# A change to a kernel

A Trainium2 kernel in raw Bass. Each change is traced through the code before it is run; then its result is given, and at the end why.

## The reference

~~~python
import numpy as np
import jax
import jax.numpy as jnp
def _softmax(x, axis=-1):
    return jax.nn.softmax(x, axis=axis)
def _gelu(x):
    return jax.nn.gelu(x, approximate=True)
def _silu(x):
    return jax.nn.silu(x)
def _sigmoid(x):
    return jax.nn.sigmoid(x)
def _layernorm(x, axis=-1, eps=1e-05):
    m = jnp.mean(x, axis=axis, keepdims=True)
    v = jnp.var(x, axis=axis, keepdims=True)
    return (x - m) / jnp.sqrt(v + eps)
def _scatter_add(tgt, idx, src, axis=0):
    return tgt.at[idx].add(src)
def _segment_sum(src, seg, n):
    return jax.ops.segment_sum(src, seg, n)
kernel_name = 'mk_adj_preln_d1_adj_r2_1dba7e'
def setup_inputs(seed: int=0):
    np.random.seed(seed)
    _w = jnp.asarray
    def _rec_inputs():
        import jax
        import jax.numpy as jnp
        _gk = jax.random.key(seed)
        x = -0.0002928 + 1 * jax.random.normal(jax.random.fold_in(_gk, 1), (4096, 256), jnp.float32)
        _a = jax.random.bernoulli(jax.random.fold_in(_gk, 2), 0.000488281, (4096, 4096))
        _a = jnp.logical_or(_a, jnp.swapaxes(_a, -1, -2))
        _a = jnp.logical_or(_a, jnp.eye(4096, dtype=bool))
        _af = _a.astype(jnp.float32)
        _af = _af * jax.random.uniform(jax.random.fold_in(_gk, 3), (4096, 4096), jnp.float32, 0.05, 1)
        adj = _af
        return (x, adj)
    x, adj = _rec_inputs()
    def _L0_gnn_setup():
        import jax, jax.numpy as jnp
        import numpy as np
        N = 4096
        DIN = 256
        DOUT = 256
        key = jax.random.key(seed)
        k1, k2, k3 = jax.random.split(key, 3)
        x = jax.random.normal(k1, (N, DIN), dtype=jnp.float32)
        adj = jax.random.uniform(k2, (N, N), dtype=jnp.float32)
        W = jax.random.normal(k3, (DIN, DOUT), dtype=jnp.float32) * (1.0 / np.sqrt(DIN))
        b = jnp.zeros((DOUT,), dtype=jnp.float32)
        return {'x': x, 'adj': adj, 'W': W, 'b': b}
    _L0_gnn_all = _L0_gnn_setup()
    _L0_gnn_in = {k: v for k, v in _L0_gnn_all.items() if k in ('W', 'b')}
    del _L0_gnn_all
    return {'x': x, 'adj': adj, 'L0_gnn_W': _L0_gnn_in['W'], 'L0_gnn_b': _L0_gnn_in['b']}
def reference(x, adj, L0_gnn_W, L0_gnn_b):
    import jax
    import jax.numpy as jnp
    def _L0_gnn_ref(x, adj, W, b):
        import jax, jax.numpy as jnp
        import numpy as np
        N = 4096
        DIN = 256
        DOUT = 256
        rowsum = adj.sum(axis=1)
        d_inv_sqrt = jnp.where(rowsum > 0, rowsum ** (-0.5), 0.0)
        normalized_adj = d_inv_sqrt[:, None] * adj * d_inv_sqrt[None, :]
        support = normalized_adj @ x
        out = support @ W + b
        return jax.nn.relu(out)
    h = jnp.maximum(_layernorm(x, axis=-1), 0.0)
    x = x + _L0_gnn_ref(h, adj, L0_gnn_W, L0_gnn_b)
    return x
_drawn_inputs = setup_inputs
def setup_inputs(seed=0):
    import zlib
    import numpy as np
    out = dict(_drawn_inputs(seed))
    spreads = {'L0_gnn_b': (0.0, 0.1)}
    factors = {}
    for name, (base, spread) in spreads.items():
        noise = np.random.default_rng([zlib.crc32(name.encode()), seed]).standard_normal(out[name].shape)
        drawn = base * np.exp(spread * noise) if base else spread * noise
        out[name] = jnp.asarray(drawn.astype(out[name].dtype))
    for name, factor in factors.items():
        out[name] = (out[name] * factor).astype(out[name].dtype)
    return out
~~~

## The kernel

This version passes the check below.

~~~python
from contextlib import ExitStack
import numpy as np
import concourse.bass as bass
from concourse import mybir
ALU = mybir.AluOpType
ACT = mybir.ActivationFunctionType
AX = mybir.AxisListType
F32 = mybir.dt.float32
BF16 = mybir.dt.bfloat16
F32R = mybir.dt.float32r
P = 128
QN = 4
R = 32
BANK = 512
DMA = 16
EPS = 1e-5
TINY = float(np.finfo(np.float32).tiny)
def at_least(eng, sem, value):
    if not isinstance(value, int) or value > 0:
        eng.wait_ge(sem, value)
def build(nc, x, adj, w, b, out):
    N, D = x.shape
    SPAN = N // QN
    NT = SPAN // R
    TG = 4
    NS = NT // TG
    GW = TG * R
    KD = D // P
    XP = 4
    XT = NT // XP
    AR = 4
    RING = 4
    SUMMED = 5
    WHOLE = 3
    QA = QN - 1
    TAKEN = 2
    FIRST_TAKES = 2
    SPLIT = 1
    BUSY = 4
    D_AT = 2
    LAG = 4
    adj_rows = adj.rearrange("(q t r) c -> t r q c", q=QN, r=R)
    x_rows = x.rearrange("(q t r) f -> q r t f", q=QN, r=R)
    out_rows = out.rearrange("(q t r) f -> t q r f", q=QN, r=R)
    def left_groups(T):
        return TG * (T * (T - 1) // 2 + T)
    def left_end(n):
        T, s = divmod(n, TG)
        return left_groups(T) + (s + 1) * T
    PAIRS = TG * (NS - 1) // 2
    def pair(u):
        i, s = divmod(u, TG)
        if i < NS // 2 - 1:
            return (NS - 2 - i, s), (i, s)
        return (i, 2 * s), (i, 2 * s + 1)
    def right_groups(u):
        return left_groups(NS) + NS * u
    def place(k):
        if k < TG:
            return NT - TG + k
        T, s = pair((k - TG) // 2)[k % 2]
        return TG * T + s
    def group_end(k):
        if k < TG:
            return left_groups(NS) - TG + k + 1
        u = (k - TG) // 2
        return right_groups(u + 1) if k % 2 else right_groups(u) + NS - 1 - pair(u)[0][0]
    def finished(groups):
        return sum(group_end(k) + LAG <= groups for k in range(NT)) if groups > left_groups(NS) else 0
    with ExitStack() as ctx:
        def sb(name, shape, dt=F32):
            return ctx.enter_context(nc.sbuf_tensor(name, shape, dt))
        def ps(name, shape):
            return ctx.enter_context(nc.psum_tensor(name, shape, F32))
        def sem(name):
            return ctx.enter_context(nc.semaphore(name))
        w_sb = sb("w_sb", [P, KD, D])
        b_sb = sb("b_sb", [P, D])
        ident = sb("ident", [P, P])
        same_r = sb("same_r", [P, P])
        own_q = sb("own_q", [P, QN])
        minus_half = sb("minus_half", [P, XT])
        stats = sb("stats", [P, NT, 6])
        mean2 = sb("mean2", [P, XT])
        mean_dif = sb("mean_dif", [P, XT])
        mean_dif2 = sb("mean_dif2", [P, XT])
        m2 = sb("m2", [P, XT])
        m2_eps = sb("m2_eps", [P, XT])
        mean = sb("mean", [P, NT])
        var = sb("var", [P, NT])
        rstd = sb("rstd", [P, NT])
        natural = [sb(f"natural{s}", [P, QN, SPAN]) for s in range(TG)]
        diag = [sb(f"diag{s}", [P, TG, P]) for s in range(TG)]
        at = [sb(f"at{k}", [P, TG, P]) for k in range(RING)]
        hi = [sb(f"hi{k}", [P, TG, P], F32R) for k in range(RING)]
        lo = [sb(f"lo{k}", [P, TG, P], F32R) for k in range(RING)]
        part_sum = sb("part_sum", [P, NT, QN])
        own_part = sb("own_part", [P, QN])
        row_sum = sb("row_sum", [P, 1])
        row_safe = [sb(f"row_safe{e}", [P, 1]) for e in range(2)]
        row_pos = [sb(f"row_pos{e}", [P, 1]) for e in range(2)]
        row_pow = [sb(f"row_pow{e}", [P, 1]) for e in range(2)]
        d = sb("d", [P, NT])
        G = sb("G", [P, NT, 2, D], F32R)
        acc = sb("acc", [P, NT, D])
        x_again = sb("x_again", [P, TG, D])
        result = [sb(f"result{s}", [P, D]) for s in range(TG)]
        def half(k, i):
            return at[k][:, 2 * i:2 * i + 2, :].rearrange("p t r -> p (t r)")
        centred = [half(j // 2, j % 2) for j in range(AR)]
        hT = [half(2 + j // 2, j % 2) for j in range(AR)]
        hi_total, total = w_sb[:, 0, :], w_sb[:, 1, :]
        junk = [x_again[:, 2 * i:2 * i + 2, :].rearrange("p s f -> p (s f)").bitcast(BF16) for i in range(2)]
        bank = ps("bank", [P, TG, BANK])
        ps_hT = [ps(f"ps_hT{j}", [P, BANK]) for j in range(AR)]
        ps_sum = ps_hT
        x_landed = [sem(f"x_landed{c}") for c in range(XP)]
        x_again_landed = [sem(f"x_again_landed{s}") for s in range(TG)]
        w_landed = sem("w_landed")
        b_landed = sem("b_landed")
        consts_made = sem("consts_made")
        stats_made = sem("stats_made")
        rstd_ready = sem("rstd_ready")
        centred_ready = sem("centred_ready")
        hT_made = sem("hT_made")
        hT_ready = sem("hT_ready")
        hw_made = sem("hw_made")
        hw_ready = sem("hw_ready")
        hw_ready2 = sem("hw_ready2")
        natural_landed = [sem(f"natural_landed{s}") for s in range(TG)]
        quarter_summed = sem("quarter_summed")
        last_summed = sem("last_summed")
        diag_moved = sem("diag_moved")
        sum_made = sem("sum_made")
        own_summed = sem("own_summed")
        sum_ready = sem("sum_ready")
        pow_done = sem("pow_done")
        d_ready = sem("d_ready")
        G_ready = sem("G_ready")
        at_ready = sem("at_ready")
        hi_ready = sem("hi_ready")
        lo_ready = sem("lo_ready")
        lo_ready2 = sem("lo_ready2")
        group_used = sem("group_used")
        G_hi_made = sem("G_hi_made")
        hi_saved = sem("hi_saved")
        acc_saved = sem("acc_saved")
        hi_totalled = sem("hi_totalled")
        bank_taken = sem("bank_taken")
        biased_ready = sem("biased_ready")
        result_ready = sem("result_ready")
        stored = [sem(f"stored{s}") for s in range(TG)]
        pool_step = sem("pool_step")
        block = ctx.enter_context(nc.Block())
        def rows_of(eng, groups):
            if groups and 2 * groups % RING == 0:
                with eng.Fori(0, 2) as h:
                    for e in range(2):
                        yield 2 * h + e, e * groups
            else:
                for s in range(TG):
                    yield s, s * groups
        def at_free(k, i):
            return k - (2 * RING if i < TG else RING) + 1
        def right_part(slot, first, W):
            flat = natural[slot][:, :, :].rearrange("p q c -> p (q c)")
            return flat[:, first * QN * GW:(first + W) * QN * GW].rearrange("p (q c) -> p q c", q=QN)
        def looped_pairs(eng):
            for i in range(NS // 2):
                if i < NS // 2 - 1:
                    with eng.Fori(0, 2) as h:
                        for e in range(2):
                            yield TG * i + 2 * h + e, TG * i + e, e
                else:
                    for e in range(2):
                        yield TG * i + e, TG * i + e, e
        @block.sync
        def _(sp):
            for c in range(XP):
                for q in range(QN):
                    sp.dma_start(acc[q * R:(q + 1) * R, c * XT:(c + 1) * XT, :],
                                 x_rows[q, :, c * XT:(c + 1) * XT, :]).then_inc(x_landed[c], DMA)
                if c == 0:
                    sp.dma_start(w_sb[:, :, :], w.rearrange("(k p) n -> p k n", p=P)).then_inc(w_landed, DMA)
            for n in range(NT):
                s = n % TG
                if n >= TG:
                    sp.wait_ge(quarter_summed, QA * (n - TG + 1))
                    sp.wait_ge(last_summed, QA * (n - TG + 1))
                    sp.wait_ge(diag_moved, n - TG + 1)
                    if n >= 2 * TG:
                        sp.wait_ge(at_ready, left_end(n - TG) - TG * (n // TG - 1))
                for q in range(QN):
                    sp.dma_start(natural[s][q * R:(q + 1) * R, :, :],
                                 adj_rows[n, :, :, q * SPAN:(q + 1) * SPAN]).then_inc(natural_landed[s], DMA)
            sp.dma_start(b_sb[:, :], b.partition_broadcast(P)).then_inc(b_landed, DMA)
            def load_pair(u):
                first = 0
                for T, s in pair(u):
                    W = NS - 1 - T
                    for q in range(QN):
                        sp.dma_start(right_part(u % TG, first, W)[q * R:(q + 1) * R],
                                     adj_rows[TG * T + s, :, :, q * SPAN + GW * (T + 1):(q + 1) * SPAN]
                                     ).then_inc(natural_landed[u % TG], DMA)
                    first += W
            def load_x(k):
                for q in range(QN):
                    sp.dma_start(x_again[q * R:(q + 1) * R, k % TG, :], x_rows[q, :, place(k), :]).then_inc(
                        x_again_landed[k % TG], DMA)
            def store(k):
                sp.wait_ge(result_ready, k + 1)
                for q in range(QN):
                    sp.dma_start(out_rows[place(k), q], result[k % TG][q * R:(q + 1) * R, :]).then_inc(
                        stored[k % TG], DMA)
                if k + TG < NT:
                    load_x(k + TG)
            k = 0
            for u in range(PAIRS):
                free = left_end(NT - TG + u) if u < TG else right_groups(u - TG + 1)
                diagonal = NT - TG if u < TG else NT
                for k in range(k, finished(free - 1)):
                    store(k)
                k = finished(free - 1)
                if u < TG:
                    sp.wait_ge(quarter_summed, QA * (NT - TG + u + 1))
                    sp.wait_ge(last_summed, QA * (NT - TG + u + 1))
                    sp.wait_ge(diag_moved, NT - TG + u + 1)
                sp.wait_ge(at_ready, free - diagonal)
                load_pair(u)
                if u == 1:
                    sp.wait_ge(quarter_summed, QA * NT)
                    for f in range(TG):
                        load_x(f)
            for k in range(k, NT):
                store(k)
            for s in range(TG):
                sp.wait_ge(stored[s], QN * DMA * (NT // TG))
        @block.scalar
        def _(act):
            def sum_quarter(n, q):
                if q == 0:
                    act.wait_ge(natural_landed[n % TG], QN * DMA * (n // TG + 1))
                if q == 0:
                    at_least(act, quarter_summed, QA * n)
                elif q == 1:
                    at_least(act, last_summed, QA * min(n, WHOLE))
                else:
                    act.wait_ge(quarter_summed, QA * n + q - 1)
                nc.scalar.activation(junk[q % 2], natural[n % TG][:, q, :], ACT.Copy,
                                     accum_out=part_sum[:, n, q:q + 1]).then_inc(
                                         *((quarter_summed, 1) if q < QA else (last_summed, QA)))
            def take_hw(t):
                if t % XT == 0:
                    act.wait_ge(rstd_ready, t // XT + 1)
                act.wait_ge(hw_made, t + 1)
                nc.scalar.activation(acc[:, t, :], bank[:, t % AR, 0:D], ACT.Copy,
                                     scale=rstd[:, t:t + 1]).then_inc(hw_ready, 1)
            takes = [t for t in range(NT) if t % AR < TAKEN]
            def round_group(k, diagonal):
                act.wait_ge(at_ready, k - diagonal + 1)
                at_least(act, group_used, k - RING + 1)
                nc.scalar.copy(hi[k % RING][:, :, :], at[k % RING][:, :, :]).then_inc(hi_ready, 1)
            def round_diag(k, n):
                act.wait_ge(diag_moved, n + 1)
                at_least(act, group_used, k - RING + 1)
                nc.scalar.copy(hi[k % RING][:, :, :], diag[n % TG][:, :, :]).then_inc(hi_ready, 1)
            for t in takes[:FIRST_TAKES]:
                take_hw(t)
            i = FIRST_TAKES
            for n in range(SUMMED):
                for q in range(QN if n < WHOLE else QA):
                    sum_quarter(n, q)
                    if i < len(takes):
                        take_hw(takes[i])
                    i += 1
            k = 0
            for n in range(NT):
                T, s = divmod(n, TG)
                if T >= 1:
                    act.wait_ge(group_used, left_groups(T) - TG + s + 1)
                    nc.scalar.copy(acc[:, n - TG, :], bank[:, s, 0:D]).then_inc(hi_saved, 1)
                quarters = list(range(QA)) if SUMMED <= n + 1 < NT else []
                for g in range(T):
                    round_group(k, TG * T)
                    k += 1
                    if T >= BUSY and quarters:
                        sum_quarter(n + 1, quarters.pop(0))
                if s == TG - 1:
                    for j in range(TG):
                        round_diag(k, TG * T + j)
                        k += 1
                for q in quarters:
                    sum_quarter(n + 1, q)
            for k in range(k, right_groups(PAIRS)):
                round_group(k, NT)
        @block.gpsimd
        def _(pool):
            step = [0]
            def then(ins):
                step[0] += 1
                ins.then_inc(pool_step, 1)
                pool.wait_ge(pool_step, step[0])
            then(nc.gpsimd.memset(minus_half[:, :], -0.5))
            then(nc.gpsimd.memset(ident[:, :], 0.0))
            then(nc.gpsimd.memset(same_r[:, :], 0.0))
            then(nc.gpsimd.memset(own_q[:, :], 0.0))
            then(nc.gpsimd.affine_select(out=ident[:, :], in_=ident[:, :], compare_op=ALU.not_equal, fill=1.0,
                                         base=0, pattern=[[-1, P]], channel_multiplier=1))
            for q in range(QN):
                v = same_r[:, :].rearrange("p (a r) -> p a r", a=QN)
                then(nc.gpsimd.affine_select(out=v, in_=v, compare_op=ALU.not_equal, fill=1.0,
                                             base=-q * R, pattern=[[0, QN], [-1, R]], channel_multiplier=1))
                then(nc.gpsimd.memset(own_q[q * R:(q + 1) * R, q:q + 1], 1.0))
            pool.sem_inc(consts_made, 1)
            def centre(i):
                for j in range(AR):
                    t = AR * i + j
                    at_least(pool, hT_made, t - AR + 1)
                    nc.gpsimd.tensor_scalar(centred[j], acc[:, t, :], mean[:, t:t + 1],
                                            0.0, ALU.subtract, ALU.max).then_inc(centred_ready, 1)
            for c in range(XP):
                tiles = slice(c * XT, (c + 1) * XT)
                st = stats[:, tiles, :]
                pool.wait_ge(stats_made, (c + 1) * XT)
                then(nc.gpsimd.tensor_tensor(out=mean2[:, :], in0=st[:, :, 1], in1=st[:, :, 4], op=ALU.add))
                then(nc.gpsimd.tensor_scalar(mean[:, tiles], mean2[:, :], 0.5, None, ALU.mult))
                centre(c * XT // AR)
                then(nc.gpsimd.tensor_tensor(out=mean_dif[:, :], in0=st[:, :, 1], in1=st[:, :, 4], op=ALU.subtract))
                nc.gpsimd.tensor_tensor(out=m2[:, :], in0=st[:, :, 2], in1=st[:, :, 5], op=ALU.add)
                then(nc.gpsimd.tensor_tensor(out=mean_dif2[:, :], in0=mean_dif[:, :], in1=mean_dif[:, :], op=ALU.mult))
                nc.gpsimd.tensor_scalar(m2_eps[:, :], m2[:, :], 1.0 / D, EPS, ALU.mult, ALU.add)
                then(nc.gpsimd.tensor_scalar(mean_dif2[:, :], mean_dif2[:, :], 0.25, None, ALU.mult))
                then(nc.gpsimd.tensor_tensor(out=var[:, tiles], in0=mean_dif2[:, :], in1=m2_eps[:, :], op=ALU.add))
                nc.gpsimd.tensor_tensor(out=rstd[:, tiles], in0=var[:, tiles],
                                        in1=minus_half[:, :], op=ALU.pow).then_inc(rstd_ready, 1)
                centre(c * XT // AR + 1)
            def subtract(k, slot, src):
                pool.wait_ge(hi_ready, k + 1)
                at_least(pool, group_used, k - RING + 1)
                nc.gpsimd.tensor_tensor(out=lo[slot][:, SPLIT:, :], in0=src[slot][:, SPLIT:, :],
                                        in1=hi[slot][:, SPLIT:, :].bitcast(F32),
                                        op=ALU.subtract).then_inc(lo_ready2, 1)
            for T in range(NS):
                for i, (s, j0) in enumerate(rows_of(pool, T)):
                    n = TG * T + s
                    for g in range(max(T, 1)):
                        if g < T:
                            subtract(left_groups(T) + s * T + g, (j0 + g) % RING, at)
                        if g == min(D_AT, max(T - 1, 0)):
                            at_least(pool, d_ready, n - 1)
                            pool.wait_ge(sum_ready, n + 1)
                            nc.gpsimd.tensor_tensor(out=row_pow[i % 2][:, :], in0=row_safe[i % 2][:, :],
                                                    in1=minus_half[:, 0:1], op=ALU.pow).then_inc(pow_done, 1)
                            pool.wait_ge(pow_done, n + 1)
                            nc.gpsimd.tensor_tensor(out=d[:, bass.ds(n, 1)], in0=row_pow[i % 2][:, :],
                                                    in1=row_pos[i % 2][:, :], op=ALU.mult).then_inc(d_ready, 1)
                for j in range(TG):
                    subtract(left_groups(T) + TG * T + j, j, diag)
            for u, _, _ in looped_pairs(pool):
                for j in range(NS):
                    subtract(right_groups(u) + j, j % RING, at)
        @block.vector
        def _(dve):
            def moments(i):
                for j in range(AR):
                    t = AR * i + j
                    nc.vector.bn_stats(stats[:, t, :], acc[:, t, :]).then_inc(stats_made, 1)
            def move_hT(i):
                for j in range(AR):
                    t = AR * i + j
                    dve.wait_ge(hT_made, t + 1)
                    at_least(dve, hw_made, t - AR + 1)
                    nc.vector.tensor_copy(hT[j], ps_hT[j][:, 0:D]).then_inc(hT_ready, 1)
            def move_diag(n):
                T, s = divmod(n, TG)
                dve.wait_ge(natural_landed[s], QN * DMA * (T + 1))
                if T >= 1:
                    dve.wait_ge(lo_ready, left_groups(T) - TG + s + 1)
                    dve.wait_ge(lo_ready2, left_groups(T) - TG + s + 1)
                nc.vector.transpose(diag[s][:, :, :].rearrange("p t (q r) -> p q t r", q=QN),
                                    natural[s][:, :, T * GW:(T + 1) * GW].rearrange("p q (t c) -> p q t c", c=R)
                                    ).then_inc(diag_moved, 1)
            def take_hw(i):
                for j in range(TAKEN, AR):
                    t = AR * i + j
                    dve.wait_ge(hw_made, t + 1)
                    nc.vector.tensor_scalar(acc[:, t, :], bank[:, j, 0:D], rstd[:, bass.ds(t, 1)], None,
                                            ALU.mult).then_inc(hw_ready2, 1)
            dve.wait_ge(x_landed[0], QN * DMA)
            moments(0)
            moments(1)
            dve.wait_ge(x_landed[1], QN * DMA)
            moments(2)
            move_hT(0)
            moments(3)
            move_hT(1)
            for c in range(1, XP):
                dve.wait_ge(rstd_ready, c)
                if c + 1 < XP:
                    dve.wait_ge(x_landed[c + 1], QN * DMA)
                with dve.Fori(c * XT // AR, (c + 1) * XT // AR) as i:
                    if c + 1 < XP:
                        moments(i + XT // AR)
                    take_hw(i - 2)
                    move_hT(i)
                move_diag(c - 1)
            dve.wait_ge(rstd_ready, XP)
            take_hw(NT // AR - 2)
            move_diag(TG - 1)
            def subtract(k, src=at):
                slot = k % RING
                dve.wait_ge(hi_ready, k + 1)
                at_least(dve, group_used, k - RING + 1)
                nc.vector.tensor_tensor(out=lo[slot][:, 0:SPLIT, :], in0=src[slot][:, 0:SPLIT, :],
                                        in1=hi[slot][:, 0:SPLIT, :].bitcast(F32),
                                        op=ALU.subtract).then_inc(lo_ready, 1)
            def move(k, i, src):
                at_least(dve, lo_ready, at_free(k, i))
                at_least(dve, lo_ready2, at_free(k, i))
                nc.vector.transpose(at[k % RING][:, :, :].rearrange("p t (q r) -> p q t r", q=QN),
                                    src.rearrange("p q (t c) -> p q t c", c=R)).then_inc(at_ready, 1)
            def row_sums(n):
                dve.wait_ge(sum_made, n + 1)
                at_least(dve, sum_ready, n)
                nc.vector.tensor_tensor_reduce(
                    out=own_part[:, :], in0=ps_sum[n if n < TG else n % 2][:, 0:QN], in1=own_q[:, :], scale=1.0,
                    scalar=0.0, op0=ALU.mult, op1=ALU.add,
                    accum_out=row_sum[:, :]).then_inc(own_summed, 1)
                dve.wait_ge(own_summed, n + 1)
                at_least(dve, d_ready, n - 1)
                nc.vector.tensor_scalar(row_safe[n % 2][:, :], row_sum[:, :], TINY, None, ALU.max)
                nc.vector.tensor_scalar(row_pos[n % 2][:, :], row_sum[:, :], 0.0, None,
                                        ALU.is_gt).then_inc(sum_ready, 1)
            dve.wait_ge(consts_made, 1)
            dve.wait_ge(last_summed, QA * WHOLE)
            def hw_made_by(n):
                dve.wait_ge(hw_ready, n // AR * TAKEN)
                dve.wait_ge(hw_ready2, n // AR * (AR - TAKEN))
            def sum_last(n):
                T, s = divmod(n, TG)
                dve.wait_ge(natural_landed[s], QN * DMA * (T + 1))
                nc.vector.tensor_reduce(out=part_sum[:, n, QA:QN], in_=natural[s][:, QA, :], op=ALU.add,
                                        axis=AX.X).then_inc(last_summed, QA)
            def make_G(n):
                dve.wait_ge(d_ready, n + 1)
                nc.vector.tensor_scalar(G[:, n, 0, :], acc[:, n, :], d[:, n:n + 1], None,
                                        ALU.mult).then_inc(G_hi_made, 1)
                dve.wait_ge(G_hi_made, n + 1)
                nc.vector.scalar_tensor_tensor(
                    out=G[:, n, 1, :], in0=acc[:, n, :], scalar=d[:, n:n + 1],
                    in1=G[:, n, 0, :].bitcast(F32), op0=ALU.mult, op1=ALU.subtract).then_inc(G_ready, 1)
            hw_made_by(TG)
            for n in range(TG):
                if n >= WHOLE:
                    sum_last(n)
                row_sums(n)
                if n > 0:
                    make_G(n - 1)
            make_G(TG - 1)
            take_hw(NT // AR - 1)
            hw_made_by(NT)
            k = 0
            for n in range(TG - 1, NT):
                T, s = divmod(n, TG)
                if T >= 1:
                    for g in range(T):
                        move(k, s * T + g, natural[s][:, :, g * GW:(g + 1) * GW])
                        if g == 0:
                            dve.wait_ge(hi_saved, n - TG + 1)
                            nc.vector.tensor_tensor(out=acc[:, n - TG, :], in0=acc[:, n - TG, :],
                                                    in1=bank[:, s, D:2 * D], op=ALU.add).then_inc(acc_saved, 1)
                        if g > 0:
                            subtract(k - 1)
                        k += 1
                        if g == min(D_AT, T - 1):
                            row_sums(n)
                    if T < BUSY or s == TG - 1:
                        subtract(k - 1)
                if n + 1 < NT and (s < TG - 1 or T >= BUSY):
                    sum_last(n + 1)
                if T >= BUSY and s < TG - 1:
                    subtract(k - 1)
                if s < TG - 1:
                    move_diag(n + 1)
                if T >= 1:
                    make_G(n)
                if s == TG - 1:
                    for j in range(TG):
                        subtract(k, diag)
                        k += 1
                    if n + 1 < NT:
                        if T < BUSY:
                            sum_last(n + 1)
                        move_diag(n + 1)
            def finish(k):
                t, s = place(k), k % TG
                dve.wait_ge(group_used, group_end(k))
                if k < TG:
                    nc.vector.tensor_copy(hi_total, bank[:, s, 0:D]).then_inc(hi_totalled, 1)
                else:
                    nc.vector.tensor_tensor(out=hi_total, in0=bank[:, s, 0:D], in1=acc[:, t, :],
                                            op=ALU.add).then_inc(hi_totalled, 1)
                dve.wait_ge(hi_totalled, k + 1)
                nc.vector.tensor_tensor(out=total, in0=bank[:, s, D:2 * D], in1=hi_total,
                                        op=ALU.add).then_inc(bank_taken, 1)
                dve.wait_ge(bank_taken, k + 1)
                at_least(dve, stored[s], QN * DMA * (k // TG))
                nc.vector.scalar_tensor_tensor(out=result[s][:, :], in0=total, scalar=d[:, t:t + 1],
                                               in1=b_sb[:, :], op0=ALU.mult, op1=ALU.add).then_inc(biased_ready, 1)
                dve.wait_ge(biased_ready, k + 1)
                dve.wait_ge(x_again_landed[s], QN * DMA * (k // TG + 1))
                nc.vector.scalar_tensor_tensor(out=result[s][:, :], in0=result[s][:, :], scalar=0.0,
                                               in1=x_again[:, s, :], op0=ALU.max, op1=ALU.add).then_inc(result_ready, 1)
            dve.wait_ge(acc_saved, NT - TG)
            dve.wait_ge(b_landed, DMA)
            for u in range(PAIRS):
                slot = u % TG
                dve.wait_ge(natural_landed[slot], QN * DMA * (NT // TG + 2 * (u // TG + 1)))
                first = 0
                for T, s in pair(u):
                    W = NS - 1 - T
                    for g in range(W):
                        move(k, k - left_groups(NS), right_part(slot, first, W)[:, :, g * GW:(g + 1) * GW])
                        if k > left_groups(NS):
                            subtract(k - 1)
                        k += 1
                        for f in range(finished(k - 1), finished(k)):
                            finish(f)
                    first += W
            subtract(k - 1)
            for f in range(finished(k), NT):
                finish(f)
        @block.tensor
        def _(pe):
            def transpose_rows(i):
                for j in range(AR):
                    t = AR * i + j
                    pe.wait_ge(centred_ready, t + 1)
                    at_least(pe, hT_ready, t - AR + 1)
                    for f in range(KD):
                        last = nc.tensor.transpose(ps_hT[j][:, f * P:(f + 1) * P], centred[j][:, f * P:(f + 1) * P],
                                                   ident[:, :])
                    last.then_inc(hT_made, 1)
            def project(i):
                for j in range(AR):
                    t = AR * i + j
                    pe.wait_ge(hT_ready, t + 1)
                    if j < TAKEN:
                        at_least(pe, hw_ready, (i - 1) * TAKEN + j + 1)
                    else:
                        at_least(pe, hw_ready2, (i - 1) * (AR - TAKEN) + j - TAKEN + 1)
                    for f in range(KD):
                        last = nc.tensor.matmul(bank[:, j, 0:D], hT[j][:, f * P:(f + 1) * P], w_sb[:, f, :],
                                                start=(f == 0), stop=(f == KD - 1))
                    last.then_inc(hw_made, 1)
            pe.wait_ge(consts_made, 1)
            pe.wait_ge(w_landed, DMA)
            transpose_rows(0)
            transpose_rows(1)
            project(0)
            with pe.Fori(1, NT // AR - 1) as i:
                transpose_rows(i + 1)
                project(i)
            def add_up(n, slot):
                pe.wait_ge(quarter_summed, QA * (n + 1))
                pe.wait_ge(last_summed, QA * (n + 1))
                nc.tensor.matmul(ps_sum[slot][:, 0:QN], same_r[:, :], part_sum[:, n, :],
                                 start=True, stop=True).then_inc(sum_made, 1)
            pe.wait_ge(hT_ready, NT)
            for n in range(WHOLE):
                add_up(n, n)
            project(NT // AR - 1)
            for n in range(WHOLE, TG):
                add_up(n, n)
            def multiply(k, slot, s, g, first, last):
                pe.wait_ge(hi_ready, k + 1)
                for j in range(TG):
                    nc.tensor.matmul(bank[:, s, :], hi[slot][:, j, :],
                                     G[:, g * TG + j, :, :].rearrange("p a f -> p (a f)"),
                                     start=(first and j == 0), stop=False)
                pe.wait_ge(lo_ready, k + 1)
                for j in range(TG):
                    if j == SPLIT:
                        pe.wait_ge(lo_ready2, k + 1)
                    mm = nc.tensor.matmul(bank[:, s, D:2 * D], lo[slot][:, j, :], G[:, g * TG + j, 0, :],
                                          start=False, stop=(last and j == TG - 1))
                mm.then_inc(group_used, 1)
            pe.wait_ge(hw_ready, NT // AR * TAKEN)
            pe.wait_ge(hw_ready2, NT // AR * (AR - TAKEN))
            for T in range(NS):
                for i, (s, j0) in enumerate(rows_of(pe, T) if T else ()):
                    n = TG * T + s
                    pe.wait_ge(own_summed, n - 1)
                    add_up(n, i % 2)
                    pe.wait_ge(acc_saved, n - TG + 1)
                    for g in range(T):
                        multiply(left_groups(T) + s * T + g, (j0 + g) % RING, s, g, g == 0, False)
                pe.wait_ge(G_ready, TG * (T + 1))
                for s in range(TG):
                    multiply(left_groups(T) + TG * T + s, s, s, T, T == 0, True)
            for u, static_u, e in looped_pairs(pe):
                j = 0
                for part, (T, _) in enumerate(pair(static_u)):
                    pe.wait_ge(bank_taken, 2 * u + part + 1)
                    for g in range(NS - 1 - T):
                        multiply(right_groups(u) + j, j % RING, 2 * e + part, T + 1 + g, g == 0, g == NS - 2 - T)
                        j += 1
INPUTS = ["x", "adj", "L0_gnn_W", "L0_gnn_b"]
def kernel(**inputs):
    import concourse.bacc as bacc
    from concourse.bass_utils import run_bass_kernel_spmd
    nc = bacc.Bacc("TRN2", target_bir_lowering=False, num_devices=1)
    arrays, args = {}, []
    for name in INPUTS:
        a = np.ascontiguousarray(inputs[name])
        arrays[f"in_{name}"] = a
        args.append(nc.dram_tensor(f"in_{name}", a.shape, mybir.dt.from_np(a.dtype), kind="ExternalInput").ap())
    out = nc.dram_tensor("out", arrays["in_x"].shape, F32, kind="ExternalOutput").ap()
    build(nc, *args, out)
    r = run_bass_kernel_spmd(nc, [arrays], core_ids=[0])
    return r.results[0]["out"]
~~~

## The check

Each version is built for the chip and then run in the instruction-level simulator with its race detector on. The run must end, and the outputs must be finite and agree with the reference within bounds. A version can fail by a data race, a semaphore race, a deadlock, NaN or inf, wrong values, a read of memory that it has not written, or a refusal by the build. The simulator fills memory that was never written with NaN and refuses most reads of bytes that still belong to an earlier tile.

## Change 1, to the kernel above

~~~diff
--- before.py
+++ after.py
@@ -33,8 +33,9 @@
     SUMMED = 5
     WHOLE = 3
     QA = QN - 1
-    TAKEN = 2
-    FIRST_TAKES = 2
+    CENTRED = 3
+    TAKEN = 3
+    FIRST_TAKES = 5
     SPLIT = 1
     BUSY = 4
     D_AT = 2
@@ -121,7 +122,9 @@
         consts_made = sem("consts_made")
         stats_made = sem("stats_made")
         rstd_ready = sem("rstd_ready")
+        mean_ready = sem("mean_ready")
         centred_ready = sem("centred_ready")
+        centred_ready2 = sem("centred_ready2")
         hT_made = sem("hT_made")
         hT_ready = sem("hT_ready")
         hw_made = sem("hw_made")
@@ -313,17 +316,18 @@
                 then(nc.gpsimd.memset(own_q[q * R:(q + 1) * R, q:q + 1], 1.0))
             pool.sem_inc(consts_made, 1)
             def centre(i):
-                for j in range(AR):
+                for j in range(CENTRED, AR):
                     t = AR * i + j
                     at_least(pool, hT_made, t - AR + 1)
                     nc.gpsimd.tensor_scalar(centred[j], acc[:, t, :], mean[:, t:t + 1],
-                                            0.0, ALU.subtract, ALU.max).then_inc(centred_ready, 1)
+                                            0.0, ALU.subtract, ALU.max).then_inc(centred_ready2, 1)
             for c in range(XP):
                 tiles = slice(c * XT, (c + 1) * XT)
                 st = stats[:, tiles, :]
                 pool.wait_ge(stats_made, (c + 1) * XT)
                 then(nc.gpsimd.tensor_tensor(out=mean2[:, :], in0=st[:, :, 1], in1=st[:, :, 4], op=ALU.add))
                 then(nc.gpsimd.tensor_scalar(mean[:, tiles], mean2[:, :], 0.5, None, ALU.mult))
+                pool.sem_inc(mean_ready, 1)
                 centre(c * XT // AR)
                 then(nc.gpsimd.tensor_tensor(out=mean_dif[:, :], in0=st[:, :, 1], in1=st[:, :, 4], op=ALU.subtract))
                 nc.gpsimd.tensor_tensor(out=m2[:, :], in0=st[:, :, 2], in1=st[:, :, 5], op=ALU.add)
@@ -365,6 +369,12 @@
                 for j in range(AR):
                     t = AR * i + j
                     nc.vector.bn_stats(stats[:, t, :], acc[:, t, :]).then_inc(stats_made, 1)
+            def centre(i):
+                for j in range(CENTRED):
+                    t = AR * i + j
+                    at_least(dve, hT_made, t - AR + 1)
+                    nc.vector.tensor_scalar(centred[j], acc[:, t, :], mean[:, bass.ds(t, 1)],
+                                            0.0, ALU.subtract, ALU.max).then_inc(centred_ready, 1)
             def move_hT(i):
                 for j in range(AR):
                     t = AR * i + j
@@ -391,21 +401,32 @@
             moments(1)
             dve.wait_ge(x_landed[1], QN * DMA)
             moments(2)
+            dve.wait_ge(mean_ready, 1)
+            centre(0)
+            centre(1)
+            moments(3)
             move_hT(0)
-            moments(3)
-            move_hT(1)
             for c in range(1, XP):
+                dve.wait_ge(mean_ready, c + 1)
                 dve.wait_ge(rstd_ready, c)
                 if c + 1 < XP:
                     dve.wait_ge(x_landed[c + 1], QN * DMA)
                 with dve.Fori(c * XT // AR, (c + 1) * XT // AR) as i:
+                    centre(i)
                     if c + 1 < XP:
                         moments(i + XT // AR)
-                    take_hw(i - 2)
-                    move_hT(i)
-                move_diag(c - 1)
+                    if c > 1:
+                        take_hw(i - 2)
+                    move_hT(i - 1)
+                if c == 1:
+                    take_hw(0)
+                    take_hw(1)
+                    move_diag(0)
+                    move_diag(1)
+            move_diag(2)
             dve.wait_ge(rstd_ready, XP)
             take_hw(NT // AR - 2)
+            move_hT(NT // AR - 1)
             move_diag(TG - 1)
             def subtract(k, src=at):
                 slot = k % RING
@@ -535,7 +556,10 @@
             def transpose_rows(i):
                 for j in range(AR):
                     t = AR * i + j
-                    pe.wait_ge(centred_ready, t + 1)
+                    if j < CENTRED:
+                        pe.wait_ge(centred_ready, i * CENTRED + j + 1)
+                    else:
+                        pe.wait_ge(centred_ready2, i * (AR - CENTRED) + j - CENTRED + 1)
                     at_least(pe, hT_ready, t - AR + 1)
                     for f in range(KD):
                         last = nc.tensor.transpose(ps_hT[j][:, f * P:(f + 1) * P], centred[j][:, f * P:(f + 1) * P],
~~~

### Trace

1. The diff, in order.
 - Constants: `TAKEN` 2→3, `FIRST_TAKES` 2→5, new `CENTRED = 3`. These set who drains `bank[:, j, 0:D]` and who writes `centred[j]` (halves of `at[0]`, `at[1]`).
 - Semaphores `mean_ready` and `centred_ready2` are new.
 - Pool `centre` does j=3 only and increments `centred_ready2`. `pool.sem_inc(mean_ready, 1)` follows the mean of each chunk.
 - Vector gains `centre(i)` for j=0..2, which reads `acc` and `mean`, writes `centred[j]` and increments `centred_ready`.
 - The Vector prologue and chunk loop are reordered: `centre(i)`, `moments`, `take_hw(i - 2)` only for `c > 1`, `move_hT(i - 1)`. After the c==1 loop come `take_hw(0)`, `take_hw(1)`, `move_diag(0)`, `move_diag(1)`. `move_diag(2)` and a last `move_hT(7)` follow.
 - PE `transpose_rows` waits on `centred_ready` or `centred_ready2`.
 Sizes in use: NT=32, AR=4, XT=8, XP=4, so i runs over 0..7.

2. New names. Does `mean` exist before Vector reads it? Pool writes it under `then(...)`, which waits `pool_step`, and only then runs `pool.sem_inc(mean_ready, 1)`. Vector waits `mean_ready` 1 before `centre(0)` and `centre(1)` (tiles 0..7), and `c + 1` before the loop of chunk c (tiles 8c..8c+7). The write has completed before the increment, so this closes. The operands are SBUF fp32 tiles and a [P,1] scalar, and `centred[j]` is a [P,256] half of `at`; VectorE may read and write all of them.

3. Counts in `transpose_rows`. For i=0, j=0..2 needs `centred_ready` 1,2,3, and j=3 needs `centred_ready2` 1. For i=1 the values are 4,5,6 and 2. For i=7 they are 22,23,24 and 8. Vector supplies 3 per i and Pool 1 per i, in the same order. The counts match.

4. Overwriting `centred[j]`. Vector `centre(i)` waits `at_least(dve, hT_made, t - AR + 1)`: t=4 needs 1, which means tile 0 has been transposed out of the same buffer. Pool keeps the same wait for j=3. Writer and reader are ordered.

5. Reading `acc` before it is overwritten. ScalarE `take_hw(t)` writes `acc[:, t, :]` after `hw_made` t+1. That follows the projection, which follows the transpose, which follows `centred_ready` for that tile, so Vector's read in `centre` has finished. The `bn_stats` read precedes `rstd_ready` through `stats_made`. This closes.

6. Vector prologue by hand. `moments(0)`, `moments(1)` give `stats_made` 8, so Pool can make the first means, and `mean_ready` reaches 1. `centre(0)` gives `centred_ready` 3. PE transposes tiles 0, 1, 2 with no `hT_ready` needed, giving `hT_made` 3; with Pool's tile 3 it is 4. `centre(1)` needs `hT_made` 1,2,3, which are available. `moments(3)` gives `stats_made` 16. `move_hT(0)` needs `hT_made` 1..4, and `hT_ready` becomes 4. The prologue runs through.

7. Chunk c=1, entry. `mean_ready` 2 requires Pool to finish its first chunk, whose `centre(1)` for t=7 needs `hT_made` 4: met. `rstd_ready` 1 comes before that centre. `x_landed[2]` is a DMA with no dependence. The loop is `Fori(2, 4)`, so i=2, then i=3.

8. Trip i=2. `centre(2)` has t=8,9,10 and needs `hT_made` 5,6,7. PE `transpose_rows(1)` needs `centred_ready` 4..6 (done), `centred_ready2` 2 (Pool) and `hT_ready` 1..4 (done), so `hT_made` reaches 8. `moments(4)` follows. With c=1, `take_hw` is skipped. `move_hT(1)` has t=4..7, needs `hT_made` 5..8 and `hw_made` 1..4. PE `project(0)` has i-1=-1: its values are (-1)*3+j+1 = -2,-1,0 for `hw_ready` and (-1)*1+3-3+1 = 0 for `hw_ready2`. `at_least` drops all four, so `hw_made` reaches 4. `move_hT(1)` completes and `hT_ready` is 8.

9. Trip i=3, first part. `centre(3)` has t=12,13,14 and needs `hT_made` 9,10,11. PE's loop at i=1 runs `transpose_rows(2)`: `centred_ready` 7,8,9 come from `centre(2)`, `centred_ready2` 3 from Pool in chunk 1 after `hT_made` 8, and `hT_ready` 5..8 is there. `hT_made` reaches 12. `moments(5)` has its data.

10. Trip i=3, last part: `move_hT(2)`, t=8..11. The line `at_least(dve, hw_made, t - AR + 1)` asks for 5,6,7,8. Can PE reach `hw_made` 8? That is tile t=7, in `project(1)` with j=3. For j=0..2 the wait is `hw_ready` ≥ (1-1)*3+j+1 = 1,2,3. ScalarE's first takes are t=0,1,2,4,5, so 3 arrives after `rstd_ready` 1 and `hw_made` 3. Tiles 4,5,6 are projected and `hw_made` is 7.

11. Tile 7. `project` takes the else branch with `hw_ready2, (i - 1) * (AR - TAKEN) + j - TAKEN + 1` = 0*1+3-3+1 = 1. Inside PE's `Fori` i is a register expression, so `at_least` emits the wait in any case; the needed value is 1. Who increments `hw_ready2`? Only Vector's `take_hw`, on `for j in range(TAKEN, AR)`, j=3. The first such call was `take_hw(i - 2)` at i=2 in the old loop, ahead of `move_hT(2)`. Now `if c > 1:` removes it for c=1, and `take_hw(0)` stands in `if c == 1:` after the loop has ended.

12. Could anything else release it? ScalarE increments `hw_ready`, not `hw_ready2`. Pool increments neither. Vector is in-order (the Trainium skill's TensorE page gives ACT and DVE strict FIFO queues), and the wait on `hw_made` 8 stands ahead of `take_hw(0)` in its stream. PE's projection of tile 7 stands behind its wait on `hw_ready2` 1. The cycle is: Vector `move_hT(2)` at t=11 → `hw_made` 8 → PE `project(1)` j=3 → `hw_ready2` 1 → Vector `take_hw(0)`, behind `move_hT(2)`. All four numbers are independent of timing.

13. Is the offset of `move_hT(i - 1)` enough to dodge this? Projecting tile 7 needs `hT_ready` 8, from `move_hT(1)`, which is complete. The loop, though, calls `move_hT(2)` at i=3, which reuses `hT[3]` and so needs tile 7 projected. The lag of one does not spare it.

14. Remaining places. ScalarE's five first takes reach t=5, needing `hw_made` 6, which is reached. Chunk c=2 would run `take_hw(i - 2)` at i=4 as `take_hw(2)`, keeping the index sequence 0,1,2,...,5, then 6 and 7 later; the counts total 8 for `hw_ready2` and 24 for `hw_ready`, equal to the final waits. `move_diag(0..3)` is issued once each. `consts_made` and the PSUM layout are untouched. No unordered access was found on the part that runs before the stop.

15. Weighing. Accesses before trip i=3 are ordered by `hT_made`, `hT_ready`, `mean_ready` and `hw_made`. The first fault met is the cycle of step 12, certain on every schedule: Vector stops at `hw_made` 8 and PE at `hw_ready2` 1, with ScalarE, Pool and the later SP loads left waiting behind them. The forecast is a deadlock.

Verdict before the run: it deadlocks (chance of passing: 2 in 100).

### Result

The version deadlocked.

~~~text
DeadlockException: Deadlock detected!
simulate(): machine quiescent with 29 timeline(s) still parked — deadlock:
  core 0 I-1924: parked on SemWait { wait: SyncWait { sync_type: semaphore, id: 116, ant_name: Some("hT_made"), wait_mode: sem_ge_imm, wait_value: Some(16), wait_reg: None }, receive_overhead_ns: 35 }
  core 0 I-3194: parked on SemWait { wait: SyncWait { sync_type: semaphore, id: 118, ant_name: Some("hw_made"), wait_mode: sem_ge_reg, wait_value: None, wait_reg: Some("DVE_tmp_3167") }, receive_overhead_ns: 7 }
[cut]
~~~

## Trying a fix

Step 12 has the cycle: the Vector `hw_made` register wait is `move_hT(2)`, t=11, wanting 8; `hT_made` 16 fits Pool's `centre(4)`, t=19. The message is cut. `take_hw(i - 2)` must precede each move. Step 14 miscounts: ScalarE's 5+18 slots give 23 takes, not 24; `FIRST_TAKES` needs 6.

~~~diff
--- before.py
+++ after.py
@@ -36,5 +36,5 @@
     CENTRED = 3
     TAKEN = 3
-    FIRST_TAKES = 5
+    FIRST_TAKES = 6
     SPLIT = 1
     BUSY = 4
@@ -416,10 +416,7 @@
                     if c + 1 < XP:
                         moments(i + XT // AR)
-                    if c > 1:
-                        take_hw(i - 2)
+                    take_hw(i - 2)
                     move_hT(i - 1)
                 if c == 1:
-                    take_hw(0)
-                    take_hw(1)
                     move_diag(0)
                     move_diag(1)
~~~

Trip i=2 now supplies `hw_ready2` 1 before trip 3 asks for `hw_made` 8, and `take_hw(1)` finds tile 7 projected from `move_hT(1)`. Every later trip repeats that order. `hw_ready` ends at 6+18 = 24 and `hw_ready2` at 8, as the final waits ask. The sixth early take needs only `hw_made` 7. `rstd_ready` c covers the tiles taken in chunk c. The remaining risk is an ordering hidden behind the first stop, which looks small. Chance of passing: 92 in 100.

The patched version passed the check.

The run confirms that the two edits together pass; neither was tested alone, and the patched version was not run on a chip. They cure both faults. Given up are the late place of `take_hw(0)` and `take_hw(1)`, and a sixth take now precedes ScalarE's first sum. The cause says the take "must precede each move". It need not: `move_hT(i - 1)` needs `hw_ready2` only up to i - 2, which `take_hw(i - 3)` supplies, so the take could follow the move in its own trip.

## Why change 1 failed

A wait must not stand, in an in-order stream, ahead of the only increment that it depends on through another engine. That follows from the code, with the strict FIFO Vector queue of the Trainium skill's TensorE page. The printed lines show Vector's wait on `hw_made` without its value, and PE's wait on `hw_ready2` is not among them; both the value 8 and the PE wait are read from the code. Before the change, `take_hw(i - 2)` stood in every trip ahead of `move_hT(i)`.

The second rule is that the takes issued must add up to the count awaited; 16 entries for 2 + 18 places used to guarantee it. A chip would hang too; not run.

The trace in hindsight. The trace's forecast was right, and by the true cause. Steps 10 to 12 decided it.

Step 14 is false where it says "the counts total 8 for `hw_ready2` and 24 for `hw_ready`, equal to the final waits". The summing loop has 3*4 + 2*3 = 18 slots, so `takes[23]`, tile 30, is never taken, and `pe.wait_ge(hw_ready, NT // AR * TAKEN)` would never be met. This second deadlock lies behind the first and was never run by itself. The patched version lacks it: six first takes and 18 slots cover the 24 entries.

To carry over. When a drain is moved past a loop, check for each trip whether a wait inside the loop depends on that drain through another engine. When work is shared out anew between engines, count the slots that issue it against the total that the final waits demand.
